# A change to a kernel

A Trainium2 kernel in raw Bass. Each change is traced through the code before it is run; then its result is given, and at the end why.

## The inputs

The reference program's inputs, by name, type and shape:

~~~text
x: float32 [6250, 256]
src: int32 [200000]
dst: int32 [200000]
L0_gnn_W: float32 [3, 256, 256]
L0_gnn_al: float32 [3, 8, 32]
L0_gnn_ar: float32 [3, 8, 32]
L0_gnn_b: float32 [3, 256]
L0_mix_Wq: float32 [256, 256]
L0_mix_Wkv: float32 [512, 256]
L0_mix_Wproj: float32 [256, 256]
L0_mix_bproj: float32 [256]
L0_ffn_gamma: float32 [256]
L0_ffn_beta: float32 [256]
L0_ffn_Wr: float32 [256, 8]
L0_ffn_br: float32 [8]
L0_ffn_W1: float32 [8, 256, 512]
L0_ffn_b1: float32 [8, 512]
L0_ffn_W2: float32 [8, 512, 256]
L0_ffn_b2: float32 [8, 256]
~~~

## The kernel

This version passes the check below. Parts that the changes do not touch are left out, as marked.

~~~python
import numpy as np
import concourse.bass as bass
from concourse import mybir
from contextlib import ExitStack
F32 = mybir.dt.float32
BF16 = mybir.dt.bfloat16
I32 = mybir.dt.int32
U32 = mybir.dt.uint32
U16 = mybir.dt.uint16
ALU = mybir.AluOpType
ACT = mybir.ActivationFunctionType
AX = mybir.AxisListType
P = 128
N = 6250
E = 200000
C = 256
H = 8
D = C // H
LAYERS = 3
NT = -(-N // P)
NP = NT * P
CH = 4
SLOT = CH * P
RING = 4
LISTS = 2 * RING
BATCH = 4
HALF = 2
LEAST = 5
CTL = 11
BLK = P + P // D
THIRD = 21846
CELL = 64
SHIFT = (SLOT // CELL).bit_length() - 1
CELLS = 32
EP = CELLS * CELL * P
NO_NODE = 65535
SLOTS_MAX = EP // SLOT + LISTS
TOTAL_MAX = NT * SLOTS_MAX
ROUNDS = TOTAL_MAX // P + 9
BIG = 4096
EXT = C + 3 * H
MSG = H * (D + 1)
ROW = MSG + 2 * H
UV = 2 * H
PARTS = 3
EXPERTS = 8
HID = 512
HB = HID // P
SLOPE = 0.2
LEAK = 0.01
EPS = 1e-5
R_LOGIT, R_MAX, R_INDEX, R_D, R_T, R_W12, R_W = 0, 8, 16, 24, 28, 32, 40
SAFE = 60.0
LOW = -1e30
K_ID, K_IOTA, K_BASE, K_VALID, K_CELL, K_CINV, K_TRI, K_LAST, K_MASK, K_ONE, K_NODE = (
# ... lines 56 to 58 left out
K_PREV = K_NODE + NT + 1
K_NEXT = K_PREV + NT
K_ALL = K_NEXT + NT
# ... lines 62 to 79 left out
def build(nc, a, out):
    es = ExitStack()
    with es:
        def sb(name, shape, dt=F32):
            return es.enter_context(nc.sbuf_tensor(name, shape, dt))
        def sem(name):
            return es.enter_context(nc.semaphore(name))
        table = [nc.dram_tensor(f"table{l}", (NP, ROW), F32).ap() for l in range(LAYERS)]
        xnT_d = nc.dram_tensor("xnT_d", (NT, P, C), F32).ap()
        qT_d = nc.dram_tensor("qT_d", (NT, P, C), F32).ap()
        ctl_d = nc.dram_tensor("ctl_d", (NT, CTL), I32).ap()
        row_lists = nc.dram_tensor("row_lists", (ROUNDS * P * SLOT * 2,), I32).ap()
        dst_lists = nc.dram_tensor("dst_lists", (ROUNDS * P * SLOT,), U16).ap()
        dst16_d = nc.dram_tensor("dst16_d", (EP,), U16).ap()
        kc = sb("kc", [P, K_ALL])
        ident, iota = kc[:, K_ID:K_IOTA], kc[:, K_IOTA:K_BASE]
        ones = kc[:, K_ONE:K_ONE + P]
        node = kc[:, K_NODE:K_PREV]
        base, valid = kc[:, K_BASE:K_VALID], kc[:, K_VALID:K_CELL]
        res = sb("res", [P, NT, C])
        wext = sb("wext", [P, LAYERS, 2, EXT])
        b_bc = sb("b_bc", [P, LAYERS, C])
        bproj = sb("bproj", [P, C])
        wqT = sb("wqT", [P, 2, C])
        wkvT = sb("wkvT", [P, 2, 2 * C])
        wpT = sb("wpT", [P, 2, C])
        w1 = sb("w1", [P, EXPERTS, 2, HID])
        w2 = sb("w2", [P, EXPERTS, HB, C])
        b1 = sb("b1", [P, EXPERTS * HB])
        b2 = sb("b2", [EXPERTS, C])
        wr = sb("wr", [P, 2, EXPERTS])
        gb = sb("gb", [P, 4])
        br = sb("br", [P, EXPERTS])
        eler = sb("eler", [P, NT, 3 * H])
        uvb = sb("uvb", [P, NT + 1, PARTS, UV], BF16)
        meta = sb("meta", [P, LISTS, CH, 2], I32)
        dstb = sb("dstb", [P, LISTS, SLOT], U16)
        iota_t = sb("iota_t", [P, P])
        gat = sb("gat", [P, RING, CH, ROW])
        dl = sb("dl", [P, CH])
        sel = sb("sel", [P, CH, P])
        selT = sb("selT", [P, SLOT], BF16)
        lg2 = sb("lg2", [P, CH, UV])
        lg = sb("lg", [P, CH, H])
        msg = sb("msg", [P, 2, CH, MSG])
        zb = sb("zb", [P, MSG], BF16)
        ctl = sb("ctl", [1, NT, CTL], I32)
        small = sb("small", [P, 256])
        ismall = sb("ismall", [P, 64], I32)
        bst = sb("bst", [P, 3, 6])
        bag = sb("bag", [P, 3, 2])
        deviate = sb("deviate", [P, 1])[:]
        warm = sb("warm", [P, 2])
        xn = sb("xn", [P, 2, C])
        xT = sb("xT", [P, 2, 2, P])
        hrow = sb("hrow", [P, 2, ROW])
        rec = sb("rec", [P, H])
        region = sb("region", [P, 3584])
        dcell = region[:, 0:CELLS * CELL].bitcast(I32).rearrange("p (a b) -> p a b", b=CELL)
        albc = region[:, 2048:2048 + LAYERS * C].rearrange("p (l c) -> p l c", c=C)
        arbc = region[:, 2816:2816 + LAYERS * C].rearrange("p (l c) -> p l c", c=C)
        d16 = msg[:, 0, :, :].rearrange("p c m -> p (c m)")[:, 0:EP // P // 2].bitcast(U16)
        hit = gat[:, :, :, :].rearrange("p a b c -> p (a b c)")
        kept_rows = hit[:, 0:4 * 2 * SLOT].rearrange("p (j w) -> p j w", j=4)
        list_at = ismall[:, 40:44]
        xnTs = region[:, 0:256].rearrange("p (b n) -> p b n", b=2)
        span_flag = ismall[0:1, 8:9]
        second = msg[:, 1, :, :].rearrange("p c m -> p (c m)")
        mv = second[:, 0:2 * NT].rearrange("p (t w) -> p t w", w=2)
        rstd = second[:, 2 * NT:3 * NT]
        seg = msg[:, 0, :, :].rearrange("p c m -> p (c m)")[:, 0:H * P].rearrange("p (h n) -> p h n", h=H)
        uv = region[:, 256:256 + NT * UV].rearrange("p (t w) -> p t w", w=UV)
        neg = region[:, 256:768]
        epos = region[:, 768:1280]
        kq = region[:, 1280:1792]
        vx = region[:, 1792:1792 + C + 1]
        ctxk = region[:, 2060:2060 + 2 * BLK].rearrange("p (b n) -> p b n", b=2)
        ats = region[:, 2316 + 8:2572 + 8]
        qTs = region[:, 2580:2836].rearrange("p (b n) -> p b n", b=2)
        den = region[:, 2836:2844].rearrange("p (b h) -> p b h", b=2)
        att = region[:, 2844:3100]
        gT = region[:, 0:1024].rearrange("p (s b n) -> p s b n", s=2, b=HB)
        yacc = region[:, 1024:1536].rearrange("p (s c) -> p s c", s=2)
        rt = region[:, 1536:1600]
        wT = region[0:EXPERTS, 1700:1828]
        mi8 = region[:, 1830:1838].bitcast(U32)
        def by_head(x):
            return x.rearrange("p (h d) -> p h d", h=H)
        bank = [es.enter_context(nc.psum_tensor(f"bank{i}", [P, 512], F32)) for i in range(8)]
        acc = bank[0]
        uv_p = bank[2]
        y_psum = (bank[1], bank[7])
        q_psum = bank[1][:, 0:C]
        tp = hp = bank[3]
        ex_p = bank[4][:, 0:CH * H].rearrange("p (c h) -> p c h", h=H)
        turned_p = (bank[6], bank[7]), (bank[0], bank[1])
        first_tp, first_hp = (tp, bank[2]), (bank[4], bank[5])
        bias_p = y_psum[1][:, C:2 * C]
        x_in, k_in, w_in, d_in, late_in, experts_in = map(sem, ("x_in", "k_in", "w_in", "d_in", "late_in", "experts_in"))
        ext_ready, var_ready, std_ready, ctl_ready = map(sem, ("ext_ready", "var_ready", "std_ready", "ctl_ready"))
        step_ready, step_summed = sem("step_ready"), sem("step_summed")
        turn_taken = sem("turn_taken")
        mask_ready, offset_ready, at_written, rows_in, rows_real, rows_turned, rows_whole, rows_kept, lists_kept = map(
            sem, ("mask_ready", "offset_ready", "at_written", "rows_in", "rows_real", "rows_turned", "rows_whole",
                  "rows_kept", "lists_kept"))
        ctl_out, ctl_in, zeros_ready = sem("ctl_out"), sem("ctl_in"), sem("zeros_ready")
        d16_ready, d16_out = sem("d16_ready"), sem("d16_out")
        xn_ready, xn_free, xT_psum, xT_ready = map(sem, ("xn_ready", "xn_free", "xT_psum", "xT_ready"))
        xT_out = [sem("xT_out0"), sem("xT_out1")]
        h_done, hp_free = ([sem(f"{n}{l}") for l in range(LAYERS)] for n in ("h_done", "hp_free"))
        row_out = [[sem(f"row_out{l}_{b}") for b in range(1 if l else 2)] for l in range(LAYERS)]
        (meta_in, list_ready, gathered, selT_ready, uv_ready, logit_ready, ex_ready,
         slot_done, tile_first, tile_last, half_ready, agg_done, acc_free) = (
            [sem(f"{n}{l}") for l in range(LAYERS)] for n in (
                "meta_in", "list_ready", "gathered",
                "selT_ready", "uv_ready", "logit_ready", "ex_ready", "slot_done", "tile_first", "tile_last",
                "half_ready", "agg_done", "acc_free"))
        xo_ready, xoT_psum, xoT_ready = (
            [sem(f"{n}{l}") for l in range(LAYERS - 1)] for n in ("xo_ready", "xoT_psum", "xoT_ready"))
        seg_free, seg_meta, seg_rows, seg_max, seg_turned = (
            [sem(f"{n}{l}") for l in range(LAYERS)] for n in ("seg_free", "seg_meta", "seg_rows", "seg_max", "seg_turned"))
        extremes, extremesT, spread, spread_done, span_ready, uvb_ready = map(
            sem, ("extremes", "extremesT", "spread", "spread_done", "span_ready", "uvb_ready"))
        selT_first = sem("selT_first")
        slot_in = [[sem(f"slot_in{l}_{r}") for r in range(RING)] for l in range(LAYERS)]
        xnT_in, mix_psum, exp_ready, kq_ready, mix_free, q_out, ctx_done, ctx_ready = map(
            sem, ("xnT_in", "mix_psum", "exp_ready", "kq_ready", "mix_free", "q_out",
                  "ctx_done", "ctx_ready"))
        qT_in, at_psum, at_ready, atT_psum, ats_ready, o_psum, o_free = map(
            sem, ("qT_in", "at_psum", "at_ready", "atT_psum", "ats_ready", "o_psum", "o_free"))
        f_var, f_std = sem("f_var"), sem("f_std")
        f_xn, f_tp, f_xT, f_lg, f_d, f_t, f_w, f_wT_p, f_wT, f_h, f_g, f_y, f_yd, f_acc = map(
            sem, ("f_xn", "f_tp", "f_xT", "f_lg", "f_d", "f_t", "f_w", "f_wT_p", "f_wT", "f_h", "f_g",
                  "f_y", "f_yd", "f_acc"))
        f_out = sem("f_out")
        ROWS = [[16 * (NT // 2 + 2), 16 * (NT // 2 + 1)]] + [[16 * (NT + 1), 0]] * (LAYERS - 1)
        LATE = 6
        AHEAD = LISTS
        block = es.enter_context(nc.Block())
        def tile_slots(eng, T, columns=(3, 9)):
            row = ctl[0:1, bass.ds(T, 1), columns[0]:columns[1]].rearrange("a b c -> a (b c)")
            _, values = nc.values_load_multi_w_load_instructions(row, engines=[eng.engine], min_val=0, max_val=TOTAL_MAX)
            return values
        def tile_loads(eng, T):
            row = ctl[0:1, bass.ds(T, 1), 0:5].rearrange("a b c -> a (b c)")
            _, values = nc.values_load_multi_w_load_instructions(row, engines=[eng.engine], min_val=0, max_val=EP - SLOT)
            return values
        def ring_rounds(eng):
            return eng.value_load(ctl[0:1, 0:1, 10:11].rearrange("a b c -> a (b c)"), min_val=NT // LISTS, max_val=TOTAL_MAX // LISTS)
        def exact_asked(eng, l):
            eng.wait_ge(ctl_in, 16)
            eng.wait_ge(span_ready, l + 1)
            return eng.value_load(span_flag, min_val=0, max_val=1)
        @block.sync
        def _(sp):
            sp.dma_start(dcell, a["dst"].rearrange("(p a b) -> p a b", p=P, b=CELL)).then_inc(d_in, 16)
            sp.dma_start(kc[:], a["consts"]).then_inc(k_in, 16)
            for l in range(LAYERS):
                sp.dma_start(wext[:, l, :, 0:C], a["W"][l].rearrange("(k p) c -> p k c", p=P)).then_inc(w_in, 16)
            sp.dma_start(albc, a["al"].rearrange("(a l) c -> a l c", a=1).to_broadcast([P, LAYERS, C])).then_inc(w_in, 16)
            sp.dma_start(arbc, a["ar"].rearrange("(a l) c -> a l c", a=1).to_broadcast([P, LAYERS, C])).then_inc(w_in, 16)
            sp.dma_start(res[:], a["x"].rearrange("(t p) c -> p t c", p=P)).then_inc(x_in, 16)
            for dst, src in ((b_bc[:], a["b"].rearrange("(a l) c -> a l c", a=1).to_broadcast([P, LAYERS, C])),
                             (bproj[:], a["bproj"].rearrange("(a c) -> a c", a=1).to_broadcast([P, C])),
                             (br[:], a["br"].rearrange("(a c) -> a c", a=1).to_broadcast([P, EXPERTS])),
                             (wqT[:], a["wqT"].rearrange("(k p) c -> p k c", p=P)),
                             (wkvT[:], a["wkvT"].rearrange("(k p) c -> p k c", p=P)),
                             (wpT[:], a["wpT"].rearrange("(k p) c -> p k c", p=P))):
                sp.dma_start(dst, src).then_inc(late_in, 16)
            sp.wait_ge(d16_ready, 1)
            sp.dma_start(dst16_d.rearrange("(p e) -> p e", p=P), d16).then_inc(d16_out, 16)
            sp.wait_ge(ctl_ready, 1)
            sp.dma_start(ctl_d, ismall[0:NT, 16:16 + CTL]).then_inc(ctl_out, 16)
            sp.wait_ge(ctl_out, 16)
            sp.dma_start(ctl[:], ctl_d.rearrange("(a t) c -> a t c", a=1)).then_inc(ctl_in, 16)
            def first_store(T, b):
                sp.wait_ge(xT_ready, T + 1)
                sp.dma_start(xnT_d[bass.ds(T, 1), :, :].rearrange("a p c -> (a p) c"),
                             xT[:, b, :, :].rearrange("p a b -> p (a b)")).then_inc(xT_out[b], 16)
                sp.wait_ge(hp_free[0], T + 3)
                sp.dma_start(table[0][bass.ds(T * P, P), :], hrow[:, b, :]).then_inc(row_out[0][b], 16)
            first_store(0, 0)
            with sp.Fori(0, NT // 2) as i:
                first_store(2 * i + 1, 1)
                first_store(2 * i + 2, 0)
            sp.wait_ge(ctl_in, 16)
            sp.wait_ge(d16_out, 16)
            for l in range(LAYERS):
                def edges_of(g, start, first):
                    return nc.s_assert_within(start + (g - first) * SLOT, 0, EP - SLOT,
                                              skip_runtime_bounds_check_because="a tile's slots end inside the padding")
                with sp.If(exact_asked(sp, l) > 0), sp.Fori(0, NT) as T:
                    start, _, last, shift, first = tile_loads(sp, T)
                    with sp.Fori(first, last + 1) as g:
                        sp.wait_ge(seg_free[l], g + shift)
                        sp.sem_inc(turn_taken, 1)
                        sp.dma_start(meta[:, 0, :, :].rearrange("p c w -> p (c w)"),
                                     a["edges"][bass.ds(2 * edges_of(g, start, first), SLOT * 2)].rearrange("(p f) -> p f", p=P)
                                     ).then_inc(seg_meta[l], 16)
                turned_lists = row_lists.rearrange("(r p k f) -> r p k f", p=P, k=P // BATCH, f=BATCH * CH * 2)
                def load_batch(b):
                    half = (b % 2) * BATCH
                    sp.dma_start(meta[:, bass.ds(half, BATCH), :, :].rearrange("p s c w -> p (s c w)"),
                                 turned_lists[bass.ds(b // (P // BATCH), 1), :, bass.ds(b % (P // BATCH), 1), :].rearrange("r p k f -> p (r k f)")
                                 ).then_inc(meta_in[l], 16)
                    sp.dma_start(dstb[:, bass.ds(half, BATCH), :].rearrange("p s e -> p (s e)"),
                                 dst_lists[bass.ds(b * (BATCH * SLOT), BATCH * SLOT)].rearrange("(a e) -> a e", a=1).to_broadcast([P, BATCH * SLOT])
                                 ).then_inc(meta_in[l], 16)
                if l == 0:
                    sp.wait_ge(lists_kept, 1)
                    rounds = ring_rounds(sp)
                sp.wait_ge(slot_done[l], BATCH - 1)
                load_batch(0)
                sp.wait_ge(meta_in[l], 32)
                sp.sem_inc(list_ready[l], BATCH - 1)
                if l == 0:
                    load_batch(1)
                    sp.wait_ge(meta_in[l], 64)
                    sp.sem_inc(list_ready[l], BATCH)
                    for dst, src in ((w1[:, :, :, :], a["W1"].rearrange("e (k p) h -> p e k h", p=P)),
                                     (w2[:, :, :, :], a["W2"].rearrange("e (k p) c -> p e k c", p=P)),
                                     (b1[:], a["b1"]), (b2[:], a["b2"]), (gb[:], a["gb"]),
                                     (wr[:], a["Wr"].rearrange("(k p) c -> p k c", p=P))):
                        sp.dma_start(dst, src).then_inc(experts_in, 16)
                with sp.Fori(2 if l == 0 else 1, LISTS // BATCH * rounds + 1) as b:
                    sp.wait_ge(slot_done[l], BATCH * b + (BATCH - 1))
                    sp.sem_inc(turn_taken, 1)
                    load_batch(b)
                    sp.wait_ge(meta_in[l], 32 * b + 32)
                    sp.sem_inc(list_ready[l], BATCH)
            sp.wait_ge(f_out, 16 * (NT + 2))
        @block.gpsimd
        def _(pool):
            pool.memset(zb[:], 0.0).then_inc(zeros_ready, 1)
            pool.memset(hrow[:], 1.0).then_inc(zeros_ready, 1)
            pool.wait_ge(ctl_in, 16)
            rounds = ring_rounds(pool)
            pool.wait_ge(d16_out, 16)
            def fetch_lists(i, j):
                at = bass.IndirectOffsetOnAxis(list_at[:, j:j + 1].bitcast(U32), 0)
                pool.wait_ge(at_written, pool.snap(4 * i + (j + 1)))
                pool.sem_inc(turn_taken, 1)
                pool.indirect_dma_start(kept_rows[:, j, :].bitcast(I32), None, a["edges"].rearrange("(s w) -> s w", w=2 * SLOT), at).then_inc(rows_in, 16)
                pool.indirect_dma_start(dstb[:, j, :], None, dst16_d.rearrange("(s w) -> s w", w=SLOT), at).then_inc(rows_in, 16)
            def keep_destinations(i, j):
                pool.dma_start(dst_lists[bass.ds((4 * i + j) * (P * SLOT), P * SLOT)].rearrange("(p w) -> p w", p=P), dstb[:, j, :]).then_inc(rows_kept, 16)
            def keep_rows(i, j):
                pool.wait_ge(rows_whole, pool.snap(4 * i + (j + 3)))
                pool.sem_inc(turn_taken, 1)
                pool.dma_start(row_lists[bass.ds((4 * i + j) * (P * SLOT * 2), P * SLOT * 2)].rearrange("(p w) -> p w", p=P),
                               kept_rows[:, j, :].bitcast(I32)).then_inc(rows_kept, 16)
            with pool.Fori(0, (rounds + 65) // 64) as i:
                for j in range(4):
                    fetch_lists(i, j)
                pool.wait_ge(rows_in, pool.snap(128 * i + 128))
                for j in range(4):
                    keep_destinations(i, j)
                for j in range(4):
                    keep_rows(i, j)
                pool.wait_ge(rows_kept, pool.snap(128 * i + 128))
                pool.sem_inc(turn_taken, 1)
            pool.sem_inc(lists_kept, 1)
            for l in range(LAYERS):
                def gather_row(m, r, c, s_done):
                    pool.indirect_dma_start(gat[:, r, c, :], None, table[l],
                                            bass.IndirectOffsetOnAxis(meta[:, m, c, 0:1].bitcast(U32), 0)
                                            ).then_inc(s_done, 16)
                def announce(r, turn):
                    pool.wait_ge(slot_in[l][r], 16 * CH * turn)
                    pool.sem_inc(gathered[l], 1)
                for b in range(len(row_out[l])):
                    if ROWS[l][b]:
                        pool.wait_ge(row_out[l][b], ROWS[l][b])
                with pool.If(exact_asked(pool, l) > 0), pool.Fori(0, NT) as T:
                    shift, first, _, _, last, _ = tile_slots(pool, T)
                    with pool.Fori(first, last + 1) as g:
                        pool.wait_ge(seg_meta[l], 16 * (g + shift))
                        pool.sem_inc(turn_taken, 1)
                        for c in range(CH):
                            gather_row(0, 0, c, seg_rows[l])
                pool.wait_ge(list_ready[l], 1)
                pool.wait_ge(slot_done[l], AHEAD)
                for c in range(CH):
                    gather_row(1, 1, c, slot_in[l][1])
                with pool.Fori(0, rounds) as i:
                    for j in range(LISTS):
                        m, before, r = (j + 2) % LISTS, (j + 1) % RING, (j + 2) % RING
                        if m % BATCH == 0:
                            pool.wait_ge(list_ready[l], LISTS * i + j + 2)
                            pool.sem_inc(turn_taken, 1)
                        pool.wait_ge(slot_done[l], LISTS * i + (j + 2 + AHEAD - RING))
                        pool.sem_inc(turn_taken, 1)
                        for c in range(CH):
# ... lines 373 to 377 left out
        def _(act):
            def row_copy(T, b, l, turn, psum):
                act.wait_ge(row_out[l][b], 16 * turn)
                act.wait_ge(h_done[l], T + 1)
                act.activation(by_head(hrow[:, b, 0:MSG])[:, :, 0:D], psum[:, 0:C].rearrange("p (h d) -> p h d", h=H), ACT.Copy)
                act.activation(hrow[:, b, MSG:ROW], psum[:, C:C + UV], ACT.Copy)
                act.activation(eler[:, bass.ds(T, 1), :].rearrange("p a c -> p (a c)"), psum[:, C:EXT], ACT.Copy).then_inc(hp_free[l], 1)
            for b in range(2):
# ... lines 386 to 389 left out
            def deviations(T, count, turn):
                act.wait_ge(var_ready, turn)
                act.activation(rstd[:, bass.ds(T, count)], rstd[:, bass.ds(T, count)], ACT.Sqrt).then_inc(std_ready, 1)
            deviations(0, 3, 1)
            def first_copy(T, b, turn):
                act.wait_ge(xT_out[b], 16 * turn)
                act.wait_ge(xT_psum, T + 1)
                act.activation(xT[:, b, :, :].rearrange("p a b -> p (a b)"), first_tp[b][:, 0:C], ACT.Copy).then_inc(xT_ready, 1)
            first_copy(0, 0, 1)
            def first_pair(i):
                first_copy(2 * i + 1, 1, i + 1)
                row_copy(2 * i, 0, 0, i + 1, first_hp[0])
                first_copy(2 * i + 2, 0, i + 2)
                row_copy(2 * i + 1, 1, 0, i + 1, first_hp[1])
# ... lines 404 to 410 left out
            def deviation(T):
                act.wait_ge(f_var, T + 1)
                act.activation(deviate, deviate, ACT.Sqrt).then_inc(f_std, 1)
            def gelu(T, e):
                act.wait_ge(f_h, EXPERTS * T + e + 1)
                for k in range(HB):
                    last = act.activation(gT[:, e % 2, k, :], bank[5 + e % 2][:, k * P:(k + 1) * P], ACT.Gelu,
                                          bias=b1[:, e * HB + k:e * HB + k + 1])
                last.then_inc(f_g, 1)
            def to_features(T):
                act.wait_ge(f_tp, T + 1)
                for c in range(2):
                    act.activation(xT[:, 0, c, :], tp[:, c * P:(c + 1) * P], ACT.Identity,
                                   bias=gb[:, 2 + c:3 + c], scale=gb[:, c:c + 1]).then_inc(f_xT, 1)
            def router_tanh(T):
                act.wait_ge(f_d, T + 1)
                act.activation(rt[:, R_T:R_T + 1], rt[:, R_D:R_D + 1], ACT.Tanh, scale=0.5).then_inc(f_t, 1)
            def weights_copy(T):
                act.wait_ge(f_wT_p, T + 1)
                act.activation(wT, hp[0:EXPERTS, P:2 * P], ACT.Copy).then_inc(f_wT, 1)
            def store_tile(T):
                act.wait_ge(f_acc, T + 1)
                act.wait_ge(f_out, 16 * (T + 2))
                act.dma_start(out[bass.ds(T * P, P), :], yacc[:, bass.ds(T % 2, 1), :].rearrange("p a c -> p (a c)")
                              ).then_inc(f_out, 16)
# ... lines 436 to 442 left out
                def warm_exp():
                    act.drain()
                    act.activation(warm[:, 1:2], warm[:, 0:1], ACT.Exp)
                def weigh(n):
                    act.wait_ge(logit_ready[l], n)
                    act.activation(ex_p, lg[:], ACT.Exp).then_inc(ex_ready[l], 1)
                def turned(T):
                    act.wait_ge(xoT_psum[l], T + 1)
                    act.activation(xT[:, 0, :, :].rearrange("p a b -> p (a b)"), tp[:, 0:C], ACT.Copy).then_inc(xoT_ready[l], 1)
                def next_rows(T):
                    row_copy(T, 0, l + 1, T + 1, hp)
                    act.drain()
                    act.dma_start(table[l + 1][bass.ds(T * P, P), :], hrow[:, 0, :]).then_inc(row_out[l + 1][0], 16)
# ... lines 456 to 471 left out
                def store_queries(T):
                    act.wait_ge(kq_ready, T + 1)
                    act.dma_start(qT_d[bass.ds(T, 1), :, :].rearrange("a p c -> (a p) c"), kq[:, C:2 * C]).then_inc(q_out, 16)
# ... lines 475 to 524 left out
                def last_tile(T, expert, following, done):
                    pairs(T, lambda part: experts(part, expert, following, done, True))
                def load_input(T):
                    act.dma_start(xnTs.rearrange("p b n -> p (b n)"),
                                  xnT_d[bass.ds(T, 1), :, :].rearrange("a p c -> (a p) c")).then_inc(xnT_in, 16)
                def load_queries(T):
                    act.dma_start(qTs.rearrange("p b n -> p (b n)"),
                                  qT_d[bass.ds(T, 1), :, :].rearrange("a p c -> (a p) c")).then_inc(qT_in, 16)
# ... lines 533 to 566 left out
        def _(dve):
            dve_v = nc.vector
            def res_tile(T):
                return res[:, bass.ds(T, 1), :].rearrange("p a c -> p (a c)")
# ... lines 571 to 578 left out
            NC = NT * CELLS
            h1 = hit[:, 0:NC].rearrange("p (t c) -> p t c", t=NT)
            h2 = hit[:, NC:2 * NC].rearrange("p (t c) -> p t c", t=NT)
            cells = [P, NT, CELLS]
            dve_v.tensor_tensor(h1, lo.unsqueeze(1).to_broadcast(cells), top.unsqueeze(2).to_broadcast(cells), ALU.is_le)
# ... lines 584 to 671 left out
            dve.wait_ge(w_in, 16 * (LAYERS + 2))
            hv = hit[:, 0:LAYERS * 2 * C].rearrange("p (l k c) -> p l k c", l=LAYERS, k=2)
            hr = hit[:, 0:LAYERS * 2 * C].rearrange("p (l h d) -> p l h d", l=LAYERS * 2, h=H)
            wflat = wext[:, :, :, :].rearrange("p l k c -> p (l k) c")
            for src, at in ((albc, C), (arbc, C + UV)):
                for l in range(LAYERS):
                    dve_v.tensor_tensor(hv[:, l], wext[:, l, :, 0:C], src[:, l:l + 1, :].to_broadcast([P, 2, C]), ALU.mult)
                dve.drain()
                dve_v.tensor_reduce(wflat[:, :, at:at + H], hr, AX.X, ALU.add)
                dve.drain()
            dve_v.tensor_scalar(wflat[:, :, C + H:C + UV], wflat[:, :, C:C + H], SLOPE, None, ALU.mult).then_inc(ext_ready, 1)
            dve.sem_inc(rows_whole, 2)
            dve.wait_ge(ctl_in, 16)
# ... lines 685 to 712 left out
            def real_rows(j):
                dve_v.tensor_copy(kept_rows[:, j, :], kept_rows[:, j, :].bitcast(I32)).then_inc(rows_real, 1)
            def whole_rows(i, j):
                dve.wait_ge(rows_turned, dve.snap(4 * i + (j + 1)))
                dve.sem_inc(turn_taken, 1)
                for half in range(2):
                    last = dve_v.tensor_copy(kept_rows[:, j, :].bitcast(I32).rearrange("p (s f) -> p f s", f=2 * CH)[:, half * CH:(half + 1) * CH, :],
                                             turned_p[j % 2][half][:].rearrange("p (f s) -> p f s", f=CH))
                last.then_inc(rows_whole, 1)
            with dve.Fori(0, groups) as i:
# ... lines 723 to 731 left out
            def stats(T, count):
                for j in range(count):
                    dve_v.bn_stats(bst[:, j, :], res_tile(T + j))
                dve.drain()
                for j in range(count):
                    dve_v.bn_aggr(bag[:, j, :], bst[:, j, :])
                dve.drain()
                dve_v.tensor_copy(mv[:, bass.ds(T, count), :], bag[:, 0:count, :])
                dve_v.tensor_scalar(rstd[:, bass.ds(T, count)], bag[:, 0:count, 1], EPS, None, ALU.add).then_inc(var_ready, 1)
            def inverse(T, count, turn):
                dve.wait_ge(std_ready, turn)
                dve.sem_inc(turn_taken, 1)
                dve_v.reciprocal(rstd[:, bass.ds(T, count)], rstd[:, bass.ds(T, count)])
                dve.drain()
            def first(T, b):
                dve.wait_ge(xn_free, T + 1)
                dve_v.tensor_scalar(xn[:, b, :], res_tile(T), mv[:, bass.ds(T, 1), 0:1].rearrange("p a b -> p (a b)"),
                                    rstd[:, bass.ds(T, 1)], ALU.subtract, ALU.mult).then_inc(xn_ready, 1)
# ... lines 750 to 760 left out
            def normalise(T):
                dve.wait_ge(f_std, T + 1)
                dve_v.reciprocal(deviate, deviate)
                dve.drain()
                dve_v.tensor_scalar(xn[:, 1, :], res_tile(T), bag[:, 0, 0:1], deviate, ALU.subtract, ALU.mult).then_inc(f_xn, 1)
# ... lines 766 to 788 left out
            def out_tile(T):
                return yacc[:, bass.ds(T % 2, 1), :].rearrange("p a c -> p (a c)")
            def gather_expert(T, e):
                dve.wait_ge(f_y, EXPERTS * T + e + 1)
                if e == 0:
                    dve.wait_ge(f_out, 16 * (T + 1))
                dve_v.scalar_tensor_tensor(out_tile(T), y_psum[e % 2][:, 0:C], rt[:, R_W + e:R_W + e + 1],
                                           res_tile(T) if e == 0 else out_tile(T), ALU.mult, ALU.add).then_inc(f_yd, 1)
                dve.drain()
            def finish_tile(T):
                dve.wait_ge(f_y, EXPERTS * T + EXPERTS)
                dve_v.tensor_tensor(out_tile(T), out_tile(T), bias_p, ALU.add)
                dve.drain()
                gather_expert(T, EXPERTS - 1)
                dve.sem_inc(f_acc, 1)
# ... lines 804 to 806 left out
                if part == 1 and T is not None:
                    weights(T)
                    gather_expert(T, 0)
                    gather_expert(T, 1)
                if part == 2:
                    if following is not None:
                        normalise(following)
                    if T is not None:
                        gather_expert(T, 2)
                        gather_expert(T, 3)
                if part == 3 and T is not None:
                    gather_expert(T, 4)
                    gather_expert(T, 5)
                if part == 4 and T is not None:
                    gather_expert(T, 6)
            def exact_maxima(l):
                dve.sem_inc(seg_free[l], 1)
                with dve.If(exact_asked(dve, l) > 0), dve.Fori(0, NT) as T:
                    shift, first, _, _, last, _ = tile_slots(dve, T)
                    dve_v.memset(seg, LOW)
                    with dve.Fori(first, last + 1) as g:
                        dve.wait_ge(seg_rows[l], 16 * CH * (g + shift))
                        dve_v.tensor_scalar(dl[:], meta[:, 0, :, 1:2].rearrange("p c w -> p (c w)"),
                                            base[:, bass.ds(T, 1)], None, ALU.subtract)
                        dve.drain()
                        for c in range(CH):
                            dve_v.tensor_scalar(sel[:, c, :], iota, dl[:, c:c + 1], LOW, ALU.not_equal, ALU.mult)
                        dve.drain()
                        for c in range(CH):
                            for h in range(H):
                                dve_v.scalar_tensor_tensor(seg[:, h, :], sel[:, c, :], gat[:, 0, c, MSG + h:MSG + h + 1],
                                                           seg[:, h, :], ALU.add, ALU.max)
                            dve.drain()
                        dve.sem_inc(seg_free[l], 1)
                    dve.sem_inc(seg_max[l], 1)
                    dve.wait_ge(seg_turned[l], T + 1)
                    for b in range(2):
                        dve_v.tensor_reduce(small[:, 96 + b * H // 2:96 + (b + 1) * H // 2],
                                            bank[6 + b][:, :].rearrange("p (h e) -> p h e", h=H // 2), AX.X, ALU.max)
                    dve.drain()
                    dve_v.tensor_copy(uv[:, bass.ds(T, 1), 0:H].rearrange("p a h -> p (a h)"), small[:, 96:96 + H])
                    dve.drain()
            def reference_logits(l):
                ext = eler[:, :, :].rearrange("p t c -> p c t")
                dve_v.tensor_reduce(small[:, 0:H], ext[:, 0:H, :], AX.X, ALU.max)
                dve_v.tensor_reduce(small[:, H:2 * H], ext[:, 0:H, :], AX.X, ALU.min)
                dve.drain()
                dve_v.tensor_scalar(small[:, H:2 * H], small[:, H:2 * H], -1.0, None, ALU.mult)
                dve.drain()
                dve.sem_inc(extremes, 1)
                dve.wait_ge(extremesT, l + 1)
                dve_v.tensor_reduce(small[0:2 * H, 16:17], tp[0:2 * H, 0:P], AX.X, ALU.max)
                dve.drain()
                dve_v.tensor_scalar(small[0:2 * H, 32:48], ident[0:2 * H, 0:2 * H], small[0:2 * H, 16:17], None, ALU.mult)
                dve.drain()
                dve.sem_inc(spread, 1)
                dve.wait_ge(spread_done, l + 1)
                dve_v.tensor_copy(small[:, 64:80], tp[:, 0:2 * H])
                dve.drain()
                dve_v.tensor_tensor(small[:, 80:80 + H], small[:, 64:64 + H], small[:, 64 + H:80], ALU.add)
                dve_v.tensor_copy(uv[:, :, 0:H], small[:, 64:64 + H].unsqueeze(1).to_broadcast([P, NT, H]))
                dve.drain()
                dve_v.tensor_reduce(small[:, 88:89], small[:, 80:80 + H], AX.X, ALU.max)
                dve.drain()
                dve_v.tensor_scalar(span_flag, small[0:1, 88:89], SAFE, None, ALU.is_gt).then_inc(span_ready, 1)
                exact_maxima(l)
                er = eler[:, :, 2 * H:3 * H]
                u, v = uv[:, :, 0:H], uv[:, :, H:UV]
                hb = [P, NT, H]
                dve_v.tensor_tensor(u, u, er, ALU.add)
                dve.drain()
                dve_v.tensor_scalar(v, u, SLOPE, None, ALU.mult)
                dve.drain()
                c = hit[:, 0:NT * H].rearrange("p (t h) -> p t h", h=H)
                dve_v.tensor_tensor(c, u, v, ALU.max)
                dve.drain()
                dve_v.tensor_tensor(u, er, c, ALU.subtract)
                dve_v.tensor_scalar(v, er, SLOPE, None, ALU.mult)
                dve.drain()
                dve_v.tensor_tensor(v, v, c, ALU.subtract)
                dve.drain()
                flat = uv[:, :, :]
                rest = hit[:, 1024:1024 + NT * UV].rearrange("p (t c) -> p t c", c=UV)
                part = [uvb[:, 0:NT, i, :] for i in range(PARTS)]
                dve_v.tensor_copy(part[0], flat)
                dve.drain()
                dve_v.tensor_tensor(rest, flat, part[0], ALU.subtract)
                dve.drain()
                dve_v.tensor_copy(part[1], rest)
                dve.drain()
                dve_v.tensor_tensor(rest, rest, part[1], ALU.subtract)
                dve.drain()
                dve_v.tensor_copy(part[2], rest).then_inc(uvb_ready, 1)
            dve_v.memset(uvb[:, NT, :, :], 0.0)
            for l in range(LAYERS):
                dve.wait_ge(hp_free[l], NT + (2 if l == 0 else 1))
                if l == 0:
                    dve.wait_ge(lists_kept, 1)
                reference_logits(l)
                dve.drain()
                dve.sem_inc(slot_done[l], AHEAD)
                dve.sem_inc(selT_ready[l], AHEAD)
                dve.sem_inc(half_ready[l], AHEAD)
                dve.sem_inc(agg_done[l], 3)
                dve.sem_inc(acc_free[l], 1)
                dve.wait_ge(ctl_in, 16)
                if l == 1:
                    dve.sem_inc(o_free, 1)
                if l == 0:
                    dve.wait_ge(late_in, 16 * LATE)
                    dve_v.tensor_tensor(b_bc[:, 2, :], b_bc[:, 2, :], bproj[:], ALU.add)
                def selectT(g, T, done):
                    dve.wait_ge(list_ready[l], g)
                    dve_v.tensor_scalar(selT[:], dstb[:, bass.ds(g % LISTS, 1), :].rearrange("p a e -> p (a e)"),
                                        node[:, bass.ds(T, 1)], None, ALU.is_equal).then_inc(done, 1)
                selectT(1, 0, selT_first)
                def rows_of(g):
                    return gat[:, bass.ds(g % RING, 1), :, :].rearrange("p a c w -> p (a c) w")
                def logits(T, g, n, g_next, T_next, opening=False):
                    dve.wait_ge(uv_ready[l], n)
                    if l + 1 < LAYERS:
                        uv_e = uv_p[:, 0:CH * UV].rearrange("p (c w) -> p c w", w=UV)
                    else:
                        uv_e = lg2[:]
                        dve_v.tensor_reduce(uv_e, uv_p[:, 0:CH * PARTS * UV].rearrange("p (c k w) -> p c w k", k=PARTS, w=UV), AX.X, ALU.add)
                        dve.drain()
                    dve.wait_ge(gathered[l], g)
                    dve_v.tensor_tensor(lg2[:], rows_of(g)[:, :, MSG:ROW], uv_e, ALU.add)
                    dve.drain()
                    if opening:
                        dve_v.tensor_scalar(iota_t[:], iota, base[:, bass.ds(T, 1)], None, ALU.add)
                    dve_v.tensor_tensor(lg[:], lg2[:, :, 0:H], lg2[:, :, H:UV], ALU.max).then_inc(logit_ready[l], 1)
                    selectT(g_next, T_next, selT_ready[l])
                def messages(g, n):
                    dve.wait_ge(ex_ready[l], n)
                    dve_v.scalar_tensor_tensor(
                        msg[:, bass.ds(n % 2, 1), :, :].rearrange("p a c (h d) -> p (a c) h d", h=H),
                        ex_p.unsqueeze(3).to_broadcast([P, CH, H, D + 1]), 1.0,
                        rows_of(g)[:, :, 0:MSG].rearrange("p c (h d) -> p c h d", h=H), ALU.min, ALU.mult)
                def select(g, n, done):
                    for half, ready in enumerate((half_ready[l], done)):
                        at = half * HALF
                        dve.wait_ge(agg_done[l], dve.snap(2 * n + half))
                        dve_v.tensor_tensor(sel[:, at:at + HALF, :], iota_t[:].unsqueeze(1).to_broadcast([P, HALF, P]),
                                            meta[:, bass.ds(g % LISTS, 1), at:at + HALF, 1:2].rearrange("p a c w -> p (a c) w").to_broadcast([P, HALF, P]),
                                            ALU.is_equal).then_inc(ready, 1)
                xo = xn[:, 0, :]
                def divide(T, n_next):
                    dve.wait_ge(agg_done[l], dve.snap(2 * n_next + 1))
                    dve_v.tensor_scalar(rec[:], by_head(acc[:, 0:MSG])[:, :, D], 1e-37, None, ALU.max)
                    dve.drain()
                    dve_v.reciprocal(rec[:], rec[:])
                    dve.drain()
                    dve_v.tensor_tensor(by_head(xo), by_head(acc[:, 0:MSG])[:, :, 0:D],
                                        rec[:].unsqueeze(2).to_broadcast([P, H, D]), ALU.mult).then_inc(acc_free[l], 1)
                def activate(T):
                    dve.drain()
                    dve_v.tensor_tensor(xo, xo, b_bc[:, l, :], ALU.add)
                    dve.drain()
                    if l + 1 < LAYERS:
                        dve_v.scalar_tensor_tensor(xo, xo, LEAK, xo, ALU.mult, ALU.max).then_inc(xo_ready[l], 1)
                    else:
                        dve_v.tensor_tensor(res_tile(T), res_tile(T), xo, ALU.add)
                        dve.drain()
                        dve_v.bn_stats(bst[:, 0, :], res_tile(T))
                        dve.drain()
                        dve_v.bn_aggr(bag[:, 0, :], bst[:, 0, :])
                        dve.drain()
                        dve_v.tensor_scalar(deviate, bag[:, 0, 1:2], 1.0 + EPS, EPS * EPS, ALU.mult, ALU.add).then_inc(f_var, 1)
                def pairs(T, previous, after):
                    shift, first = tile_slots(dve, T, (3, 5))
                    n_first = dve.snap(first + shift)
                    logits(T, first, n_first, first + 1, T, True)
                    messages(first, n_first)
                    if l + 1 < LAYERS:
                        end1, end2, last, g_next, unshared = tile_slots(dve, T, (5, 10))
                    if previous is not None:
                        divide(previous, n_first)
                    select(first, n_first, tile_first[l])
                    if l + 1 == LAYERS:
                        end1, end2, last, g_next, unshared = tile_slots(dve, T, (5, 10))
                    if previous is not None:
# ... lines 989 to 993 left out
                        with dve.Fori(unshared, first + 2):
                            dve.sem_inc(slot_done[l], 1)
                    else:
                        dve.drain()
                        dve.sem_inc(slot_done[l], 1)
                    after(0)
                    for part, (begin, end) in enumerate(((first + 1, end1), (end1, end2), (end2, last))):
                        with dve.Fori(begin, end) as g:
                            n = dve.snap(g + shift)
                            logits(T, g, n, g + 1, T)
                            messages(g, n)
                            select(g, n, slot_done[l])
                        after(1 + part)
                    n_last = dve.snap(last + shift)
# ... lines 1008 to 1011 left out
                def attend(T):
                    at_p = bank[5][:, 0:2 * BLK].rearrange("p (b n) -> p b n", b=2)
                    dve.wait_ge(at_psum, T + 1)
                    dve_v.tensor_scalar(den, at_p[:, :, P:BLK], 1e-6, None, ALU.max)
                    dve.drain()
                    dve_v.reciprocal(den, den)
                    dve.drain()
                    dve_v.tensor_tensor(att.rearrange("p (b h d) -> p b h d", b=2, d=D), at_p[:, :, 0:P].rearrange("p b (h d) -> p b h d", d=D),
                                        den.unsqueeze(3).to_broadcast([P, 2, P // D, D]), ALU.mult).then_inc(at_ready, 1)
                def attended(T):
                    dve.wait_ge(o_psum, T + 1)
                    dve_v.tensor_tensor(res_tile(T), res_tile(T), bank[6][:, 0:C], ALU.add).then_inc(o_free, 1)
# ... lines 1024 to 1049 left out
                    def last_tile(T, expert, following, done):
                        def after(part):
                            if part == 0 and done is not None:
                                finish_tile(done)
                            experts(part, expert, following)
                            if part == 1 and following is not None:
                                activate(following)
                        pairs(T, following, after)
# ... lines 1058 to 1081 left out
        def _(pe):
# ... lines 1083 to 1110 left out
            def project(T, l, b, hp, s_before=None):
                pe.wait_ge(hp_free[l], T + 1)
                for k in range(2):
                    last = pe.matmul(hp[:, 0:EXT], xT[:, b, k, :], wext[:, l, k, :], start=(k == 0), stop=(k == 1))
                    if k == 0 and s_before is not None:
                        last.then_inc(s_before, 1)
                last.then_inc(h_done[l], 1)
            def turn_tile(src, s_done, tp=tp):
                pe.transpose(tp[:, 0:P], src[:, 0:P], ident)
                pe.transpose(tp[:, P:2 * P], src[:, P:C], ident).then_inc(s_done, 1)
            def first(T, b):
                pe.wait_ge(xn_ready, T + 2)
                turn_tile(xn[:, 1 - b, :], xT_psum, first_tp[1 - b])
                pe.wait_ge(xT_ready, T + 1)
                project(T, 0, b, first_hp[b], xn_free)
# ... lines 1126 to 1132 left out
            def zeros(dst, start, stop):
                return pe.matmul(dst, zb[:, 0:P], zb[:, 0:dst.shape[1]], start=start, stop=stop)
            def turn_next(T):
                pe.wait_ge(f_xn, T + 1)
                turn_tile(xn[:, 1, :], f_tp)
            def route(T):
                pe.wait_ge(f_xT, 2 * (T + 1))
                for c in range(2):
                    last = pe.matmul(hp[:, 0:EXPERTS], xT[:, 0, c, :], wr[:, c, :], start=(c == 0), stop=(c == 1))
                last.then_inc(f_lg, 1)
            def turn_weights(T):
                pe.wait_ge(f_w, T + 1)
                pe.matmul(hp[0:EXPERTS, P:2 * P], rt[:, R_W:R_W + EXPERTS], ident, start=True, stop=True).then_inc(f_wT_p, 1)
            def up(e):
                for k in range(HB):
                    for c in range(2):
                        last = pe.matmul(bank[5 + e % 2][:, k * P:(k + 1) * P], w1[:, e, c, k * P:(k + 1) * P],
                                         xT[:, 0, c, :], start=(c == 0), stop=(c == 1))
                last.then_inc(f_h, 1)
            def down(T, e):
                pe.wait_ge(f_g, EXPERTS * T + e + 1)
                pe.wait_ge(f_yd, EXPERTS * T + e + 1)
                if e + 1 == EXPERTS:
                    pe.wait_ge(f_wT, T + 1)
                    pe.matmul(bias_p, wT, b2[:], start=True, stop=True)
                for k in range(HB):
                    last = pe.matmul(y_psum[e % 2][:, 0:C], gT[:, e % 2, k, :], w2[:, e, k, :],
                                     start=(k == 0), stop=(k == HB - 1))
                last.then_inc(f_y, 1)
            def begin_experts(T):
                route(T)
                up(0)
                up(1)
                down(T, 0)
# ... lines 1167 to 1185 left out
            for l in range(LAYERS):
# ... lines 1187 to 1190 left out
                def prepare(T):
                    for c in range(CH):
                        if l + 1 < LAYERS:
                            for k in range(PARTS):
                                last = pe.matmul(uv_p[:, c * UV:(c + 1) * UV], selT[:, c * P:(c + 1) * P],
                                                 uvb[:, bass.ds(T, 1), k, :].rearrange("p a w -> p (a w)"), start=(k == 0), stop=(k + 1 == PARTS))
                        else:
                            last = pe.matmul(uv_p[:, c * PARTS * UV:(c + 1) * PARTS * UV], selT[:, c * P:(c + 1) * P],
                                             uvb[:, bass.ds(T, 1), :, :].rearrange("p a k w -> p (a k w)"), start=True, stop=True)
                    last.then_inc(uv_ready[l], 1)
                def prepare_next(m, T):
                    pe.wait_ge(selT_ready[l], m)
                    prepare(T)
# ... lines 1204 to 1216 left out
                def aggregate(m, whole, count, opens=False, closes=False):
                    for half, (ready, at_least) in enumerate(((half_ready[l], m), (whole, count))):
                        pe.wait_ge(ready, at_least)
                        for c in range(half * HALF, half * HALF + HALF):
                            last = pe.matmul(acc[:, 0:MSG], sel[:, c, :], msg[:, bass.ds(m % 2, 1), c, :].rearrange("p a m -> p (a m)"),
                                             start=opens and c == 0, stop=closes and c + 1 == CH)
                        last.then_inc(agg_done[l], 1)
                def pairs(T, after, opening=None):
                    shift, first = tile_slots(pe, T, (3, 5))
                    m0 = pe.snap(first + AHEAD)
                    n0 = pe.snap(m0 + shift)
                    if opening is not None:
                        begin_experts(opening)
                    prepare_next(n0, T)
                    m1, m2, m3 = (pe.snap(v + AHEAD) for v in tile_slots(pe, T, (5, 8)))
                    pe.wait_ge(acc_free[l], T + 1)
                    aggregate(n0, tile_first[l], T + 1, opens=True)
                    after(0)
                    for part, (begin, end) in enumerate(((m0 + 1, m1), (m1, m2), (m2, m3))):
                        with pe.Fori(begin, end) as m:
                            n = pe.snap(m + shift)
                            prepare_next(n, T)
                            aggregate(n, slot_done[l], m)
                        after(1 + part)
                    n3 = pe.snap(m3 + shift)
# ... lines 1242 to 1244 left out
                def turn_last(T):
                    pe.wait_ge(xo_ready[l], T + 1)
                    pe.wait_ge(hp_free[l + 1], T + 1)
                    turn_tile(xn[:, 0, :], xoT_psum[l])
                def add_context(T):
                    pe.wait_ge(kq_ready, T + 1)
                    for b in range(2):
                        last = pe.matmul(bank[6 + b][:, 0:C + 1], kq[:, b * P:(b + 1) * P], vx, start=False, stop=False)
                    last.then_inc(mix_free, 1)
                def project_last(T):
                    pe.wait_ge(xoT_ready[l], T + 1)
                    project(T, l + 1, 0, hp)
# ... lines 1257 to 1301 left out
                    def last_tile(T, expert, following):
                        pairs(T, lambda part: experts(part, expert, following), expert)
# ... lines 1304 to 1317 left out
def kernel(**inputs):
# ... lines 1319 to 1337 left out
    for name, array in named.items():
        arrays[f"in_{name}"] = np.ascontiguousarray(array)
        aps[name] = nc.dram_tensor(f"in_{name}", array.shape, mybir.dt.from_np(array.dtype), kind="ExternalInput").ap()
    out = nc.dram_tensor("out_x", (NP, C), F32, kind="ExternalOutput").ap()
# ... lines 1342 to 1346 left out
~~~

## The check

Each version is built for the chip and then run in the instruction-level simulator with its race detector on. The run must end, and the outputs must be finite and agree with the reference within bounds. A version can fail by a data race, a semaphore race, a deadlock, NaN or inf, wrong values, a read of memory that it has not written, or a refusal by the build. The simulator fills memory that was never written with NaN and refuses most reads of bytes that still belong to an earlier tile.

## Change 1, to the kernel above

~~~diff
--- before.py
+++ after.py
@@ -144,6 +144,7 @@
         list_at = ismall[:, 40:44]
         xnTs = region[:, 0:256].rearrange("p (b n) -> p b n", b=2)
         span_flag = ismall[0:1, 8:9]
+        scratch = msg[:, :, :, :].rearrange("p b c m -> p (b c m)")
         second = msg[:, 1, :, :].rearrange("p c m -> p (c m)")
         mv = second[:, 0:2 * NT].rearrange("p (t w) -> p t w", w=2)
         rstd = second[:, 2 * NT:3 * NT]
@@ -277,21 +278,28 @@
                                      a["edges"][bass.ds(2 * edges_of(g, start, first), SLOT * 2)].rearrange("(p f) -> p f", p=P)
                                      ).then_inc(seg_meta[l], 16)
                 turned_lists = row_lists.rearrange("(r p k f) -> r p k f", p=P, k=P // BATCH, f=BATCH * CH * 2)
-                def load_batch(b):
+                def load_rows(b):
                     half = (b % 2) * BATCH
                     sp.dma_start(meta[:, bass.ds(half, BATCH), :, :].rearrange("p s c w -> p (s c w)"),
                                  turned_lists[bass.ds(b // (P // BATCH), 1), :, bass.ds(b % (P // BATCH), 1), :].rearrange("r p k f -> p (r k f)")
                                  ).then_inc(meta_in[l], 16)
+                def load_destinations(b):
+                    half = (b % 2) * BATCH
                     sp.dma_start(dstb[:, bass.ds(half, BATCH), :].rearrange("p s e -> p (s e)"),
                                  dst_lists[bass.ds(b * (BATCH * SLOT), BATCH * SLOT)].rearrange("(a e) -> a e", a=1).to_broadcast([P, BATCH * SLOT])
                                  ).then_inc(meta_in[l], 16)
+                def load_batch(b):
+                    load_rows(b)
+                    load_destinations(b)
                 if l == 0:
                     sp.wait_ge(lists_kept, 1)
                     rounds = ring_rounds(sp)
                 sp.wait_ge(slot_done[l], BATCH - 1)
-                load_batch(0)
+                load_rows(0)
+                sp.wait_ge(meta_in[l], 16)
+                sp.sem_inc(list_ready[l], BATCH - 1)
+                load_destinations(0)
                 sp.wait_ge(meta_in[l], 32)
-                sp.sem_inc(list_ready[l], BATCH - 1)
                 if l == 0:
                     load_batch(1)
                     sp.wait_ge(meta_in[l], 64)
@@ -870,6 +878,8 @@
                 dve.drain()
                 dve_v.tensor_scalar(span_flag, small[0:1, 88:89], SAFE, None, ALU.is_gt).then_inc(span_ready, 1)
                 exact_maxima(l)
+                dve.drain()
+                dve.sem_inc(slot_done[l], AHEAD)
                 er = eler[:, :, 2 * H:3 * H]
                 u, v = uv[:, :, 0:H], uv[:, :, H:UV]
                 hb = [P, NT, H]
@@ -877,7 +887,7 @@
                 dve.drain()
                 dve_v.tensor_scalar(v, u, SLOPE, None, ALU.mult)
                 dve.drain()
-                c = hit[:, 0:NT * H].rearrange("p (t h) -> p t h", h=H)
+                c = scratch[:, 0:NT * H].rearrange("p (t h) -> p t h", h=H)
                 dve_v.tensor_tensor(c, u, v, ALU.max)
                 dve.drain()
                 dve_v.tensor_tensor(u, er, c, ALU.subtract)
@@ -886,7 +896,7 @@
                 dve_v.tensor_tensor(v, v, c, ALU.subtract)
                 dve.drain()
                 flat = uv[:, :, :]
-                rest = hit[:, 1024:1024 + NT * UV].rearrange("p (t c) -> p t c", c=UV)
+                rest = scratch[:, 1024:1024 + NT * UV].rearrange("p (t c) -> p t c", c=UV)
                 part = [uvb[:, 0:NT, i, :] for i in range(PARTS)]
                 dve_v.tensor_copy(part[0], flat)
                 dve.drain()
@@ -904,7 +914,6 @@
                     dve.wait_ge(lists_kept, 1)
                 reference_logits(l)
                 dve.drain()
-                dve.sem_inc(slot_done[l], AHEAD)
                 dve.sem_inc(selT_ready[l], AHEAD)
                 dve.sem_inc(half_ready[l], AHEAD)
                 dve.sem_inc(agg_done[l], 3)
@@ -919,6 +928,7 @@
                     dve.wait_ge(list_ready[l], g)
                     dve_v.tensor_scalar(selT[:], dstb[:, bass.ds(g % LISTS, 1), :].rearrange("p a e -> p (a e)"),
                                         node[:, bass.ds(T, 1)], None, ALU.is_equal).then_inc(done, 1)
+                dve.wait_ge(meta_in[l], 32)
                 selectT(1, 0, selT_first)
                 def rows_of(g):
                     return gat[:, bass.ds(g % RING, 1), :, :].rearrange("p a c w -> p (a c) w")
~~~

### Trace

**Step 1. The hunks, in order.**
- Hunk 1 adds `scratch`, a flat view of all of `msg`.
- Hunk 2 splits `load_batch` into `load_rows` (`meta`) and `load_destinations` (`dstb`). For batch 0, `list_ready` rises by 3 after the rows alone.
- Hunk 3 adds a drain and `dve.sem_inc(slot_done[l], AHEAD)` right after `exact_maxima(l)`.
- Hunks 4 and 5 move `c` and `rest` from `hit` (all of `gat`) to `scratch`.
- Hunk 6 removes the old `slot_done` increment after `reference_logits`.
- Hunk 7 adds `dve.wait_ge(meta_in[l], 32)` before `selectT(1, 0, selT_first)`.

**Step 2. Size of the view.** MSG = 8·33 = 264, so `msg` holds 2·4·264 = 2112 floats per partition. `c` takes 0..391 (49·8). `rest` takes 1024..1807 (49·16 = 784). Both fit and do not overlap. The grouped dims `(b c m)` are contiguous. The operands are fp32 SBUF views for VectorE starting at partition 0, as before, so nothing here breaks an operand rule.

**Step 3. Who else owns `msg` bytes in layer 0?** `d16` is 0..1023 of `msg[:, 0]`, read by the sync DMA into `dst16_d`. Could `c` overwrite it while that DMA still reads? Pool executes `pool.wait_ge(d16_out, 16)` before it reaches `pool.sem_inc(lists_kept, 1)`, and DVE waits `lists_kept` before `reference_logits(0)`. The DMA is complete by then. `mv` and `rstd` sit at 1056..1202, inside `rest`. DVE reads them in `first`, and ACT's square root of `rstd` is awaited through `std_ready` in `inverse`. `hp_free[0] >= NT + 2` places all first-layer projections before the logits. The printed later users of normalised tiles read `xnT_d`, `bag` and `deviate`. `messages` overwrites both halves of `msg` in layer 0 in any case, so these values are dead already.

**Step 4. `seg` on the exact path.** `seg` is 0..1023. PE turns it and DVE waits `seg_turned[l]` at T+1 for each tile, the last (49) included. `c` is written only after that, so the PE reads are over.

**Step 5. `msg` across layers.** For l = 1, PE's last reads of `msg` are the closing aggregates of layer 0. `divide` waits `agg_done[l]` before it reads `acc`; its result feeds `xo_ready`, the transposes, the projections and `hp_free[1]`. DVE waits `hp_free[1] >= 50` before `reference_logits(1)`. The last tile's lines are partly left out, but a projection of that tile needs its finished sum. Later in the same layer `messages` writes `msg` on DVE itself, after `part[2]` has read `rest` and the drain following `reference_logits` has passed. The Trainium skill's VectorE page warns that same-engine read-after-write is unsafe without help. Each dependent pair in the tail still has its drain: `c` written, drain, `c` read; `rest` written, drain, read.

**Step 6. What does the early `slot_done` release?** At value 8:
- sync passes `slot_done >= 3` and loads `meta` and `dstb` slots 0..3, then batch 1, since its bound is 7.
- pool passes `slot_done >= 8` and gathers slot 1 into `gat[1]`. In the loop, bounds 6, 7 and 8 pass for j = 0, 1, 2, filling ring places 2, 3 and 0. j = 3 needs 9, which comes only from tile work.

So all of `gat`, and all eight slots of `meta` and `dstb`, can be written during the DVE tail.

**Step 7. Does the tail touch any of these?** After the increment it reads `eler`, `uv` (in `region`), `c` and `rest`, and writes `uv`, `c`, `rest` and `uvb`. Both `hit` uses have moved. No instruction in the tail names `gat`, `meta` or `dstb`. The tail contained no wait on another engine, so moving the increment ahead of it drops no ordering against PE, ACT, pool or sync. The only ordering lost is against the tail's own instructions.

**Step 8. Work before the increment.** On the exact path DVE reads `gat[:, 0]` and `meta[:, 0]`. Each g waits `seg_rows` at 64·(g + shift), so those gathers have landed and have also finished reading their `meta` offsets. The added `dve.drain()` stands after the If and before the increment, so DVE's reads are over. On the plain path the If is skipped and the same drain applies. For l = 0, `kept_rows` in `gat` and the list fetches into `dstb` end before `lists_kept`.

**Step 9. Batch 0 in numbers.** `meta_in[l]` starts at 0. `load_rows(0)` is the only DMA on it, so reaching 16 means the rows have landed. Then `list_ready` becomes 3 and `load_destinations(0)` is issued, bringing `meta_in` to 32. The DMA page of the Trainium skill warns that two DMAs sharing one semaphore can fill each other's counts. Here they never overlap. Later batches still wait for the full 32·b + 32 with both DMAs included; b = 1 waits 64, and the last waits its full total.

**Step 10. Who reads `dstb` on the strength of `list_ready`?** Pool's gathers use `meta` only, for which value 3 is true of slots 1..3. `selectT` reads `dstb` for g = 1, 2, 3 once `list_ready >= g`, which no longer proves the destinations landed. Does anything close this? The added `dve.wait_ge(meta_in[l], 32)` precedes `selectT(1, ...)` in DVE program order, and the calls for 2 and 3 come later on the same engine. Slot 4 needs `list_ready >= 4`, raised only after the wait for 64, in layer 0 or in the loop. That case is closed too.

**Step 11. Can the new wait be met by other increments?** Batch 1 is issued only after sync itself has seen 32. The first 32 therefore come from the two batch-0 DMAs alone; later increments only raise the value, and nothing clears it.

**Step 12. Deadlock.** DVE's wait for `meta_in` 32 needs sync past `slot_done >= 3`, and DVE has already raised that to 8. Sync needs nothing else from DVE between rows and destinations. Pool's gathers need `list_ready` and `slot_done`, both available. At l = 1 and 2, sync must first finish the previous layer's loop, just as the old wait on `list_ready[l] >= 1` required. No cycle forms.

**Step 13. Layer-0 weight loads.** `w1`, `w2`, `b1`, `b2`, `gb` and `wr` can now be loaded during the tail. They are separate tensors which the tail does not name. `table[l]` is complete before any gather through pool's `row_out` waits, placed ahead of the exact branch.

**Step 14. Weighing.** No fault was found. The riskiest new access is pool's early gather into all of `gat` during the DVE tail; it is closed by `c` and `rest` living in `scratch`, together with the drain before the increment. Second is `dstb` behind the early `list_ready`, closed by the `meta_in` wait at 32. A remaining doubt lies only in left-out lines. The forecast is a pass.

Verdict before the run: it passes the check (chance of passing: 89 in 100).

### Result

The version passed the check. It also gave the right result on a Trainium2 chip.

## Why change 1 passed

A near version failed with a semaphore race:

~~~text
SemaphoreRace: DVE (I-4836) waits for semaphore $144 meta_in1 >= 32, which can be met by SP (I-405) (incremented it to 16), SP (I-408) (incremented it to 32) and also by SP (I-405) (incremented it to 16), SP (I-453) (incremented it to 64): on hardware the wait may pass after either.
~~~

From that version to this one:

~~~diff
--- before.py
+++ after.py
@@ -300,6 +300,6 @@
                 sp.sem_inc(list_ready[l], BATCH - 1)
                 load_destinations(0)
+                sp.wait_ge(meta_in[l], 32)
                 if l == 0:
-                    sp.wait_ge(meta_in[l], 32)
                     load_batch(1)
                     sp.wait_ge(meta_in[l], 64)
~~~

The weak point is the split of batch 0. `sp.sem_inc(list_ready[l], BATCH - 1)` now vouches for `meta` only. `selectT(1, 0, selT_first)` reads `dstb`, so DVE relies on the new `dve.wait_ge(meta_in[l], 32)`. That count proves the destinations landed only if nothing but the two batch-0 DMAs can raise `meta_in` to 32.

Here SP executes `sp.wait_ge(meta_in[l], 32)` in every layer before any batch-1 load. The near version had that wait only under `if l == 0`. In layer 1 the loop starts at b = 1 and asks `slot_done` >= 7, which the early increment of 8 already meets. Batch 1 could therefore be in flight beside `load_destinations(0)`.

The message shows this on `meta_in1`: the wait for 32 can be met through I-405 and I-408, or through I-405 and I-453. I-408 is likely the batch-0 destination load, and I-453 likely the loop's destination load, since it brings the count to 64.

The deciding rule is in the message and in the Trainium skill's DMA page: a wait must not be fillable by another in-flight DMA sharing the semaphore. The early gathers are safe because `c` and `rest` moved to `scratch`, and a drain precedes the `slot_done` increment.

The trace in hindsight. The forecast was right. Step 11 decided it: "Batch 1 is issued only after sync itself has seen 32" is what the near version lacked in layer 1; steps 9 and 10 set it up. Step 6 is false in part: it says "then batch 1, since its bound is 7". That holds for layers 1 and 2; in layer 0 `load_batch(1)` has no `slot_done` bound, only the `meta_in` wait for 32, and the loop starts at b = 2 with bound 11. The conclusion of step 6 stands. Step 5 leaned on left-out last-tile lines for PE's final reads of `msg`, and step 14 kept that doubt; the clean simulator run found no race there, and the chip run gave the right result.

To carry over. When a batch's ready signal is split so that a second engine waits on the DMA semaphore itself, check in every layer that the increments of the next DMA on that semaphore are ordered after that wait or after the increments it counts, as when the issuing queue waits for that same count first, especially where an earlier release has already met the loop's other bound.
